# A change to a kernel

A Trainium2 kernel in raw Bass. Each change is traced through the code before it is run; then its result is given, and at the end why.

## The inputs

From the reference program:

~~~python
kernel_name = 'mk_prb_d1_jaxref_r8_f1d0d9'
~~~

The reference program's inputs, by name, type and shape:

~~~text
L0_attn_hidden_states: float32 [8, 256, 256]
L0_attn_w_qkvz: float32 [256, 12288]
L0_attn_w_ba: float32 [256, 64]
L0_attn_conv_w: float32 [8192, 1, 4]
L0_attn_dt_bias: float32 [32]
L0_attn_A_log: float32 [32]
L0_attn_norm_w: float32 [128]
L0_attn_w_out: float32 [4096, 256]
L0_ffn_W_up: float32 [1024, 256]
L0_ffn_b_up: float32 [1024]
L0_ffn_W_down: float32 [128, 1024]
L0_ffn_b_down: float32 [128]
L0_ffn_W_q: float32 [1024, 128]
L0_ffn_keys: float32 [8, 45, 2, 64]
L0_ffn_down_embed: float32 [2048, 128]
L0_ffn_up_embed: float32 [2048, 256]
~~~

## The kernel

This version passes the check below. Parts that the changes do not touch are left out, as marked.

~~~python
from contextlib import ExitStack
import numpy as np
import concourse.bass as bass
from concourse import mybir
F32 = mybir.dt.float32
U32 = mybir.dt.uint32
ALU = mybir.AluOpType
ACT = mybir.ActivationFunctionType
AX_X = mybir.AxisListType.X
P = 128
D = 256
KD = D // P
TILES = 16
HEADS = 16
R = 2
# ... lines 16 to 22 stand in the diff
LOADS = 16 * 11
NK = 45
K = 8
ROW = P + D
BL = 16
NB = P // BL
# ... lines 29 to 35 stand in the diff
    def level(n):
        off = (p // (2 * n) == j // (2 * n)) & (p // n == j // n + 1)
        return np.eye(P) - off
    eye = np.broadcast_to(np.eye(BL).reshape(1, BL * BL), (P, BL * BL))
# ... lines 40 to 44 left out
def program(nc, x, wkq, wvz, ckq, cvv, woh, wba, dtb, alog, nw, wup, bup, wdn, bdn, wq, keys, table, consts, out):
    ctx = ExitStack()
    with ctx:
# ... lines 48 to 51 left out
        ps = ctx.enter_context(nc.psum_tensor("ps", [P, 8, 512], F32))
# ... lines 53 to 62 left out
        def mask(c, n=1):
            m = cst[:, c * P:(c + 1) * P]
            return m if n == 1 else m.unsqueeze(1).broadcast_to([P, n, P])
# ... lines 66 to 77 left out
        gathered = sem("gathered")
# ... lines 79 to 93 left out
        sm = {n: sem(n) for n in names}
# ... lines 95 to 97 left out
        class Step:
            def __init__(self, eng, s):
                self.eng, self.s, self.n = eng, s, 0
            def did(self, ins):
                ins.then_inc(self.s, 1)
                self.n += 1
                return self.n
            def wait(self, n=None):
                self.eng.wait_ge(self.s, self.n if n is None else n)
# ... lines 107 to 112 left out
        place = {"u": 0}
        def at(name, n):
            return place["u"] * per[name] + n
        def last(name, n=None):
            return (place["u"] - 1) * per[name] + (per[name] if n is None else n)
        def end_pass(eng, n):
            eng.drain().then_inc(arrived, 1)
            eng.wait_ge(go, n + 1)
            eng.sem_inc(resumed)
# ... lines 122 to 124 left out
        N = 4 * P
# ... lines 126 to 168 left out
        ss = sb("ss", [P, 2, 4])
        rk2 = sb("rk2", [P, 4])
        km = sb("km", [P, 4, P])
        kq = sb("kq", [P, 4, P])
        DT = sb("DT", [P, TASKS, P])
        bk = sb("bk", [NB * TASKS, BL, BL])
        xr = sb("xr", [NB * TASKS, BL, BL])
        xrT = sb("xrT", [NB * TASKS, BL, BL])
# ... lines 177 to 191 left out
        E = sb("E", [P, TASKS, P])
        Y = E
        RV = sb("RV", [P, TASKS, P])
        Kd = sb("Kd", [P, 2, R, P])
        S = sb("S", [P, 2, R * P])
# ... lines 197 to 207 left out
        KCH, QCH = 0, 1
        def task(b, c, r):
            return (2 * b + c) * R + r
# ... lines 211 to 213 left out
        def _(sp):
# ... lines 215 to 229 left out
            def clear(n):
                sp.wait_ge(arrived, 4 * n + 4)
                sp.sem_inc(passed)
                sp.sem_clear(range(nums[0], nums[-1] + 1)).then_inc(go, 1)
            def load_kq(h):
                sp.dma_start(Wkq[:, :, :], wkq[bass.ds(h, 1), :, :, :].rearrange("a p k c -> p (a k) c")).then_inc(sm["w_kq"], 16)
                sp.dma_start(cwkq[:, :, :], ckq[bass.ds(h, 1), :, :, :].rearrange("a p k c -> p (a k) c")).then_inc(sm["w_kq"], 16)
            def load_wo(h):
                sp.dma_start(wo[:, :, :], woh[bass.ds(h, 1), :, :, :].rearrange("a p k c -> p (a k) c")).then_inc(sm["wo_in"], 16)
            def one_pass(f, nx, b):
                if place["u"]:
# ... lines 241 to 246 stand in the diff
                if b is not None:
                    load_wo((b + HEADS - 1) % HEADS)
                for g in range(2):
                    sp.wait_ge(sm["at_v"], at("at_v", g + 1))
                    sp.dma_start(matrices(0, g), AT2[nx][:, 4 * g:4 * g + 4, :]).then_inc(sm["blocks_out"], 16)
# ... lines 252 to 258 stand in the diff
                sp.wait_ge(sm["inv_out"], at("inv_out", 32))
                if b is not None:
                    sp.wait_ge(sm["xt_t"], at("xt_t", 2))
                for g in range(2):
# ... lines 263 to 269 stand in the diff
                    sp.wait_ge(sm["wo_in"], at("wo_in", 16))
            with sp.Fori(0, GROUPS) as g:
                clear(g)
            load_kq(0)
            sp.wait_ge(sm["w_kq"], at("w_kq", 32))
            clear(GROUPS)
            sp.wait_ge(zeroed, 2)
            for s, src in enumerate((X16, XT16)):
                sp.dma_start(matrices(1 + s), src[:, :, :]).then_inc(loaded, 16)
# ... lines 279 to 293 stand in the diff
                sp.wait_ge(sm["acc_v"], at("acc_v", b + 1))
                sp.dma_start(o[:, t:t + 2, :], acc[:, t:t + 2, :]).then_inc(s_out, 16)
# ... lines 296 to 298 left out
        def _(pe):
            mm = pe.matmul
            pe.wait_ge(loaded_x, 32)
            with pe.Fori(0, GROUPS) as g:
                pe.wait_ge(sm["xn_v"], 4)
                for k in range(KD):
                    for t in range(4):
                        done = pe.transpose(ps[:, k, t * P:(t + 1) * P], xn[:, t, k * P:(k + 1) * P], ident)
                    done.then_inc(sm["xT_t"], 1)
                pe.wait_ge(sm["xT_s"], 2)
                pe.wait_ge(loaded_up, 48)
                for t in range(4):
                    for k in range(KD):
                        done = mm(ps[:, 2, t * 64:t * 64 + 64], xTg[:, k, t * P:(t + 1) * P], wba_sb[:, k, :],
                                  start=k == 0, stop=k == KD - 1)
                done.then_inc(sm["ba_t"], 1)
                for c in range(8):
                    if c >= 2:
                        pe.wait_ge(sm["up_s"], c - 1)
                    for k in range(KD):
                        done = mm(ps[:, 3 + c % 2, :], wup_sb[:, k, c * P:(c + 1) * P], xTg[:, k, :],
# ... lines 320 to 334 left out
                for t in range(4):
                    done = pe.transpose(ps[:, 2, t * P:(t + 1) * P], h2T[:, t * P:(t + 1) * P], ident)
                done.then_inc(sm["tr_t"], 1)
                pe.wait_ge(sm["q_s"], 8)
                for t in range(4):
                    if t:
                        pe.wait_ge(sm["sim_s"], 2 * t)
                    for j in range(8):
                        done = mm(ps[:, 6 + j // 4, (j % 4) * 90:(j % 4) * 90 + 90], qTg[:, j, t * P:(t + 1) * P],
# ... lines 344 to 349 left out
            mm(ps[:, 0, :], mask(C_LE), gall, start=True, stop=True).then_inc(sm["x_t"], 1)
            mm(ps[:, 1, :], mask(C_GT), gall, start=True, stop=True).then_inc(sm["x_t"], 1)
            end_pass(pe, GROUPS)
            def finish_transposes():
                for g in range(2):
                    pe.wait_ge(sm["y_p"], at("y_p", g + 1))
                    for a in range(4 * g, 4 * g + 4):
                        done = pe.transpose(ps[:, 2 + g, (a % 4) * P:(a % 4 + 1) * P], xg[:, a, :], ident)
                    done.then_inc(sm["yt_t"], 1)
            def finish_out(g):
                pe.wait_ge(sm["wo_in"], at("wo_in", 16))
                pe.wait_ge(sm["yT_s"], at("yT_s", g + 1))
                for c in range(2):
                    for r in range(R):
                        done = mm(ps[:, 2 + g, c * D:(c + 1) * D], yT[:, task(g, c, r), :], wo[:, r, :],
# ... lines 365 to 371 stand in the diff
                    bank = (7, 6, 7, 6, 7, 6)[u]
                    if u < 4:
                        w = Wkq[:, :, u * P:(u + 1) * P] if u < 2 else Wvz[:, :, (u - 2) * P:(u - 1) * P]
                        for k in range(KD):
                            done = mm(ps[:, bank, :], w[:, k, :], xnT[:, k, bass.ds(pn * N, N)], start=k == 0, stop=k == KD - 1)
                    else:
                        for t in range(2 * (u - 4), 2 * (u - 4) + 2):
                            for k in range(KD):
                                done = mm(ps[:, bank, (t % 2) * 256:(t % 2) * 256 + 256], xb[:, k, t * P:(t + 1) * P],
                                          Wvz[:, k, 2 * P:4 * P], start=k == 0, stop=k == KD - 1)
                    done.then_inc(sm["proj_t"], 1)
                def differences(g):
                    mm(ps[:, 7 - g, :], mask(C_GT), gm[:, 4 * g:4 * g + 4, :].rearrange("p a i -> p (a i)"),
                       start=True, stop=True).then_inc(sm["diff_t"], 1)
                def products(w, bank):
                    pe.wait_ge(sm["silu_s"], at("silu_s", w + 1))
                    for t in range(4):
                        done = mm(ps[:, bank, t * P:(t + 1) * P], qkv[:, KCH, t * P:(t + 1) * P],
                                  qkv[:, w, t * P:(t + 1) * P], start=True, stop=True)
                    done.then_inc(sm["kk_t"], 1)
                def squares(w, bank):
                    pe.wait_ge(sm["sq_s"], at("sq_s", w + 1))
                    for t in range(4):
                        done = mm(ps[:, bank, t:t + 1], sq[:, w, t * P:(t + 1) * P], ones[:, 0:1], start=True, stop=True)
                    done.then_inc(sm["ss_t"], 1)
                def level_E(lv):
                    src = X16 if lv == 0 else X
                    for g in range(2):
                        if lv:
                            pe.wait_ge(sm["x_s"], at("x_s", 2 * (lv - 1) + g + 1))
                        for a in range(4 * g, 4 * g + 4):
                            done = mm(ps[:, g, (a % 4) * P:(a % 4 + 1) * P], AT_b[:, a, :], src[:, a, :], start=True, stop=True)
                        done.then_inc(sm["e_t"], 1)
                def level_X(lv, g):
# ... lines 406 to 411 left out
                    if lv < len(LEVELS) - 1:
                        for a in range(4 * g, 4 * g + 4):
                            done = mm(ps[:, 2 + g, (a % 4) * P:(a % 4 + 1) * P], src[:, a, :], E[:, a, :], start=True, stop=True)
                        done.then_inc(sm["x_t"], 1)
                    if lv == 0 and place["u"] and g == 0:
                        pe.wait_ge(sm["qs_s"], last("qs_s"))
                    if lv == 0:
                        pe.wait_ge(sm["xg_v"], at("xg_v", 2))
                    for a in range(4 * g, 4 * g + 4):
                        done = mm(ps[:, 4 + g, (a % 4) * P:(a % 4 + 1) * P], E[:, a, :], src[:, a, :], start=True, stop=True)
                    done.then_inc(sm["xt_t"], 1)
                def four(bank, c, lhs, rhs):
                    for b in range(2):
                        for r in range(R):
                            a, o = task(b, c, r), (2 * b + r) * P
                            done = mm(ps[:, bank, o:o + P], lhs(b, r, a), rhs[:, a, :], start=True, stop=True)
# ... lines 428 to 459 stand in the diff
                    level_E(2)
                    for t in range(4):
                        for r in range(R):
                            o = ((t % 2) * R + r) * P
                            done = pe.transpose(ps[:, 2 + t // 2, o:o + P], qkv_b[:, 2 + r, t * P:(t + 1) * P], ident)
                        if t % 2:
                            done.then_inc(sm["v_t"], 1)
                    pe.wait_ge(sm["e_v"], at("e_v", 5))
# ... lines 468 to 490 stand in the diff
                    if place["u"]:
# ... lines 492 to 500 stand in the diff
                        for b in range(2):
                            t = 2 * b + 1
                            done = mm(ps[:, bank, b * 256:b * 256 + 256], qkv_b[:, w, t * P:(t + 1) * P], S[:, b, :], start=True, stop=True)
                        done.then_inc(sm["ks_t"], 1)
# ... lines 505 to 524 stand in the diff
        @block.scalar
        def _(act):
            A = act.activation
            act.wait_ge(loaded_up, 48)
            with act.Fori(0, GROUPS) as g:
# ... lines 530 to 563 left out
            end_pass(act, GROUPS)
            def squares(c):
                for b in range(2):
                    for r in range(R):
                        a = task(b, c, r)
                        A(yT[:, a, :], xg[:, a, :], ACT.Square, accum_out=sumsq[:, a:a + 1]).then_inc(sm["sumsq_s"], 1)
            def finish():
# ... lines 571 to 577 stand in the diff
                    act.wait_ge(sm["proj_t"], at("proj_t", u + 1))
                    if u == 2:
                        act.wait_ge(sm["w_vz"], at("w_vz", 32))
                    if u >= 2:
                        act.wait_ge(sm["conv_v"], at("conv_v", u - 1))
                    elif place["u"]:
                        act.wait_ge(sm["conv_v"], last("conv_v", u + 3))
                    bank = (7, 6, 7, 6)[u]
                    w = cwkq[:, u, 3:4] if u < 2 else cwv[:, u - 2, 3:4]
                    A(raw[:, u % 2, :], ps[:, bank, :], ACT.Copy).then_inc(sm["tap_s"], 1)
                    A(qkv[:, u, :], ps[:, bank, :], ACT.Copy, scale=w).then_inc(sm["tap_s"], 1)
                def silu(u):
                    act.wait_ge(sm["conv_v"], at("conv_v", u + 1))
                    A(qkv[:, u, :], qkv[:, u, :], ACT.Silu).then_inc(sm["silu_s"], 1)
                    if u < 2:
                        act.wait_ge(sm["silu_s"], at("silu_s", u + 1))
                        A(sq[:, u, :], qkv[:, u, :], ACT.Square).then_inc(sm["sq_s"], 1)
                def silu_z(n):
                    act.wait_ge(sm["proj_t"], at("proj_t", 5 + n))
                    A(z[:, 2 * n:2 * n + 2, :], ps[:, 7 - n, :].rearrange("p (t c) -> p t c", t=2), ACT.Silu).then_inc(sm["z_s"], 1)
                def four_tiles(dst, g, bank):
                    return A(dst[:, 4 * g:4 * g + 4, :], ps[:, bank, :].rearrange("p (a i) -> p a i", a=4), ACT.Copy)
# ... lines 600 to 602 left out
                def take_XT(lv, g):
                    act.wait_ge(sm["xt_t"], at("xt_t", 2 * lv + g + 1))
# ... lines 605 to 611 stand in the diff
                    act.wait_ge(sm["dot_v"], at("dot_v", 1))
# ... lines 613 to 635 stand in the diff
                    for t in range(4):
                        if t % 2 == 0:
                            act.wait_ge(sm["v_t"], at("v_t", t // 2 + 1))
                        A(RV[:, R * t:R * t + R, :], ps[:, 2 + t // 2, (t % 2) * 256:(t % 2) * 256 + 256].rearrange("p (r d) -> p r d", r=R),
                          ACT.Copy, scale=knorm_b[:, t:t + 1]).then_inc(sm["rv_s"], 1)
                    act.wait_ge(sm["v_t"], at("v_t", 3))
                    for b in range(2):
                        for r in range(R):
                            a = task(b, 0, r)
# ... lines 645 to 659 stand in the diff
                        for r in range(R):
                            a = task(b, 1, r)
                            A(QS[:, b, r * P:(r + 1) * P], ps[:, 5, (2 * b + r) * P:(2 * b + r + 1) * P], ACT.Copy,
                              scale=cols_b[:, 1, a:a + 1]).then_inc(sm["qs_s"], 1)
# ... lines 664 to 679 stand in the diff
        @block.gpsimd
        def _(pool):
# ... lines 682 to 689 left out
            with pool.Fori(0, GROUPS) as g:
# ... lines 691 to 694 left out
            def finish():
                pool.wait_ge(sm["rms_v"], at("rms_v", 1))
                pool.tensor_tensor(rms[:, :], rms[:, :], minus_half, ALU.pow).then_inc(sm["rms_p"], 1)
                pool.wait_ge(sm["rms_p"], at("rms_p", 1))
                for g in range(2):
                    pool.tensor_tensor(xg[:, 4 * g:4 * g + 4, :], xg[:, 4 * g:4 * g + 4, :],
                                       rms[:, 4 * g:4 * g + 4].unsqueeze(2).broadcast_to([P, 4, P]), ALU.mult).then_inc(sm["y_p"], 1)
            def gate_sums(f, calls=1):
                pool.tensor_copy(gn[:, :].rearrange("p (t r) -> p t r", t=4),
                                 gates[:, 3, bass.ds(4 * (f // HEADS), 4), bass.ds(R * (f % HEADS), R)]).then_inc(sm["gn_p"], 1)
                pool.wait_ge(sm["gn_p"], at("gn_p", calls))
                for g in range(2):
                    pool.tensor_tensor(gm[:, 4 * g:4 * g + 4, :], mask(C_LE, 4),
                                       gn[:, 4 * g:4 * g + 4].unsqueeze(2).broadcast_to([P, 4, P]), ALU.mult).then_inc(sm["gm_p"], 1)
# ... lines 709 to 711 left out
            def gather(k0):
                pool.wait_ge(sm["pick_p"], at("pick_p", 1))
                for k in range(k0, k0 + K // 2):
                    for s in range(2):
                        m = K * s + k
# ... lines 717 to 722 stand in the diff
                    pool.wait_ge(sm["inv_out"], last("inv_out"))
                pool.tensor_copy(cols2[nx][:, :, :].rearrange("p q (t r) -> p q t r", t=4),
# ... lines 725 to 731 stand in the diff
                pool.tensor_copy(h2c[:, :], h2_all[:, bass.ds(f // 4, 1), :].rearrange("p a c -> p (a c)"))
                gather(0)
                if n is not None:
                    finish()
                    pool.wait_ge(sm["mix_v"], at("mix_v", 1))
                gather(K // 2)
                pool.wait_ge(sm["ssk_v"], at("ssk_v", 2))
                pool.tensor_tensor(norm2[nx][:, :], ss[:, :, :].rearrange("p w t -> p (w t)"), both, ALU.pow).then_inc(sm["norm_p"], 1)
                pool.wait_ge(sm["exp_done"], at("exp_done", 2))
                pool.wait_ge(sm["kq_v"], at("kq_v", 1))
                for g in range(2):
# ... lines 743 to 748 stand in the diff
            pool.memset(xg[:, :, :], 0.0).then_inc(zeroed, 1)
            pool.memset(sumsq[:, :], 0.0).then_inc(zeroed, 1)
            pool.memset(QS[:, :, :], 0.0).then_inc(zeroed, 1)
            pool.memset(z2[1][:, :, :], 0.0).then_inc(zeroed, 1)
            pool.memset(norm2[1][:, :], 0.0).then_inc(zeroed, 1)
# ... lines 754 to 768 stand in the diff
            dve.wait_ge(loaded_x, 32)
            dve.wait_ge(s_ones, 5)
            def search(st, tile, t):
# ... lines 772 to 774 left out
                st.wait()
# ... lines 776 to 881 left out
            def mean_square():
                dve.wait_ge(sm["sumsq_s"], at("sumsq_s", 4))
                V.tensor_scalar(rms[:, :], sumsq[:, :], 1.0 / P, 1e-6, ALU.mult, ALU.add).then_inc(sm["rms_v"], 1)
            def add_outputs(last_p):
                for b in range(2):
                    dve.wait_ge(sm["out_t"], at("out_t", b + 1))
                    o = acc[:, bass.ds(4 * last_p + 2 * b, 2), :].rearrange("p a d -> p (a d)")
                    V.tensor_tensor(o, o, ps[:, 2 + b, :], ALU.add).then_inc(sm["acc_v"], 1)
            def gated(c, src, rq, z):
                for b in range(2):
                    t = 2 * b + c
                    V.scalar_tensor_tensor(out=xg[:, R * t:R * t + R, :].rearrange("p r d -> p (r d)"), in0=src[:, b * 256:b * 256 + 256],
                                           scalar=rq[:, t:t + 1], in1=z[:, t, :], op0=ALU.mult, op1=ALU.mult).then_inc(sm["xg_v"], 1)
            def second_outputs(st, nx):
                qs = QS[:, :, :].rearrange("p b d -> p (b d)")
# ... lines 897 to 903 stand in the diff
                def level(lv, g):
                    dve.wait_ge(sm["e_t"], at("e_t", 2 * lv + g + 1))
                    V.tensor_tensor(E[:, 4 * g:4 * g + 4, :], ps[:, g, :].rearrange("p (a i) -> p a i", a=4), mask(C_MS + lv, 4), ALU.mult)\
                        .then_inc(sm["e_v"], 1)
                def tap(u, d):
                    if d == 1:
                        dve.wait_ge(sm["tap_s"], at("tap_s", 2 * u + 2))
                    else:
                        st.wait(taps[u, d - 1])
# ... lines 913 to 920 left out
                def triangle(g):
                    dve.wait_ge(sm["exp_done"], at("exp_done", g + 1))
                    for a in range(4 * g, 4 * g + 4):
                        st.did(V.scalar_tensor_tensor(out=AT[:, a, :], in0=km[:, a // R, :], scalar=scol[:, a:a + 1], in1=DT[:, a, :],
                                                      op0=ALU.mult, op1=ALU.mult))
                    st.wait()
                    V.tensor_tensor(AT[:, 4 * g:4 * g + 4, :], AT[:, 4 * g:4 * g + 4, :], mask(C_ID, 4), ALU.add).then_inc(sm["at_v"], 1)
# ... lines 928 to 930 left out
                def expert_mix(k0, k1):
                    for k in range(k0, k1):
                        for s in range(2):
# ... lines 934 to 941 left out
                            else:
                                st.wait(sums[s])
                                sums[s] = st.did(V.scalar_tensor_tensor(out=mix[:, s, :], in0=rows[:, m, P:ROW], scalar=zc[:, 1, m:m + 1],
                                                                        in1=mix[:, s, :], op0=ALU.mult, op1=ALU.add))
                def eliminate(j0, j1):
                    for j in range(j0, j1):
                        o = outer[:, 0:(BL - 1 - j) * (j + 1)].rearrange("n (i c) -> n i c", c=j + 1)
                        if j:
                            st.wait(last_row[0])
                        made = st.did(V.tensor_tensor(o, bk[:, j, j + 1:BL].unsqueeze(2).broadcast_to([NB * TASKS, BL - 1 - j, j + 1]),
                                                      xr[:, j:j + 1, 0:j + 1].broadcast_to([NB * TASKS, BL - 1 - j, j + 1]), ALU.mult))
# ... lines 953 to 958 stand in the diff
                    dve.wait_ge(gathered, 256 * n + 256)
                    for k in range(16):
                        expert_dot(k)
                    st.wait()
                    pr = prob_all[:, bass.ds(n // 4, 1), bass.ds((n % 4) * 16, 16)].rearrange("p a c -> p (a c)")
                    V.tensor_tensor(zc[:, 0, :], dot[:, :], pr, ALU.mult).then_inc(sm["dot_v"], 1)
                    if place["u"]:
                        dve.wait_ge(sm["o1_t"], last("o1_t"))
                        dve.wait_ge(sm["qs_s"], last("qs_s"))
                        dve.wait_ge(sm["z_s"], last("z_s"))
                        dve.wait_ge(sm["norm_p"], last("norm_p"))
                        dve.wait_ge(sm["mt_p"], last("mt_p"))
                    second_outputs(st, nx)
                    level(0, 0)
# ... lines 973 to 1036 stand in the diff
                        for r in range(R):
# ... lines 1038 to 1061 stand in the diff
    import concourse.bacc as bacc
    from concourse.bass_utils import run_bass_kernel_spmd
# ... lines 1064 to 1067 left out
    KDIM = HEADS * P
    cq, ck, cv = cwt[:KDIM].reshape(HEADS, 1, P, 4), cwt[KDIM:2 * KDIM].reshape(HEADS, 1, P, 4), cwt[2 * KDIM:].reshape(HEADS, R, P, 4)
    wh = a["L0_attn_w_qkvz"].reshape(KD, P, HEADS, 6, P).transpose(2, 1, 0, 3, 4)
    ba = a["L0_attn_w_ba"].reshape(D, HEADS, 2, R)
# ... lines 1072 to 1097 left out
~~~

## The check

Each version is built for the chip and then run in the instruction-level simulator with its race detector on. The run must end, and the outputs must be finite and agree with the reference within bounds. A version can fail by a data race, a semaphore race, a deadlock, NaN or inf, wrong values, a read of memory that it has not written, or a refusal by the build. The simulator fills memory that was never written with NaN and refuses most reads of bytes that still belong to an earlier tile. The race detector takes semaphore waits and drains, with what follows from them, as order. Queue order serves between TensorE's matmuls and transposes, except in the row-tile case below; on another engine it does not order a compute instruction's write after an earlier compute instruction's read, whatever the distance. It also counts as data races, when nothing orders them, two engines on one PSUM bank and 32-partition quadrant, reads included; two matmuls from different row tiles of one tiling mode into one bank and quadrant; and two Pool instructions in which different Q7 cores both read or both write the same 16 partitions, the cores being counted from each operand's start partition. A wait on an engine's compute instruction covers its earlier compute instructions. Most reads of SBUF or PSUM bytes last written under another tensor's name are refused, padding included.

## Change 1, to the kernel above

~~~diff
--- before.py
+++ after.py
@@ -16,7 +16,6 @@
 VH = HEADS * R
 TASKS = 8
 PASSES = 64
-U = 8
 GROUPS = 4
 C = 1024
 EH = 8
@@ -29,7 +28,6 @@
 LEVELS = [16, 32, 64]
 C_ID, C_LE, C_GT, C_SU, C_EYE, C_MS = 0, 1, 2, 3, 4, 6
 NC = C_MS + len(LEVELS)
-FIRST = GROUPS + 2
 def constants():
     i = np.arange(P)
     p, j = i[:, None], i[None, :]
@@ -241,6 +239,9 @@
                     sp.wait_ge(sm["proj_t"], last("proj_t"))
                     sp.wait_ge(sm["conv_v"], last("conv_v"))
                     sp.wait_ge(sm["out_t"], last("out_t"))
+                if f is None:
+                    load_wo((b + HEADS - 1) % HEADS)
+                    return
                 sp.dma_start(Wvz[:, :, :], wvz[bass.ds(f % HEADS, 1), :, :, :].rearrange("a p k c -> p (a k) c")).then_inc(sm["w_vz"], 16)
                 sp.dma_start(cwv[:, :, :], cvv[bass.ds(f % HEADS, 1), :, :, :].rearrange("a p k c -> p (a k) c")).then_inc(sm["w_vz"], 16)
                 sp.dma_start(xb[:, :, :], xnT[:, :, bass.ds((f // HEADS) * N, N)]).then_inc(sm["xb_in"], 16)
@@ -252,7 +253,8 @@
                 sp.wait_ge(sm["blocks_out"], at("blocks_out", 32))
                 sp.dma_start(bk[:, :, :], diagonal(0)).then_inc(sm["blocks_in"], 16)
                 sp.wait_ge(sm["conv_v"], at("conv_v", 2))
-                load_kq(((f + 1) % PASSES) % HEADS)
+                if f + 1 < PASSES:
+                    load_kq((f + 1) % HEADS)
                 sp.wait_ge(sm["elim_v"], at("elim_v", 1))
                 for s, src in enumerate((xr, xrT)):
                     sp.dma_start(diagonal(1 + s), src[:, :, :]).then_inc(sm["inv_out"], 16)
@@ -263,7 +265,8 @@
                     for s, dst in enumerate((X16, XT16)):
                         sp.dma_start(dst[:, 4 * g:4 * g + 4, :], matrices(1 + s, g)).then_inc(sm["inv_in"], 16)
                 sp.wait_ge(sm["inv_in"], at("inv_in", 64))
-                sp.wait_ge(sm["w_kq"], at("w_kq", 32))
+                if f + 1 < PASSES:
+                    sp.wait_ge(sm["w_kq"], at("w_kq", 32))
                 sp.wait_ge(sm["w_vz"], at("w_vz", 32))
                 sp.wait_ge(sm["xb_in"], at("xb_in", 16))
                 if b is not None:
@@ -279,15 +282,15 @@
             sp.wait_ge(loaded, LOADS + 32)
             one_pass(0, 0, None)
             clear(GROUPS + 1)
-            with sp.Fori(0, PASSES // U) as group:
-                for u in range(U):
-                    place["u"] = u
-                    it = U * group + u
-                    one_pass((it + 1) % PASSES, 1 - u % 2, it)
-                clear(group + FIRST)
-            place["u"] = 0
+            for n in range(PASSES):
+                place["u"] = n
+                one_pass(n + 1 if n + 1 < PASSES else None, 1 - n % 2, n)
+            place["u"] = PASSES
+            sp.wait_ge(sm["out_t"], last("out_t"))
             load_wo(HEADS - 1)
             o = out.rearrange("(t p) d -> p t d", p=P)
+            sp.wait_ge(sm["mix_v"], last("mix_v"))
+            sp.wait_ge(sm["acc_v"], last("acc_v"))
             sp.dma_start(o[:, 0:TILES - 4, :], acc[:, 0:TILES - 4, :]).then_inc(s_out, 16)
             for b in range(2):
                 t = TILES - 4 + 2 * b
@@ -365,7 +368,8 @@
                                   start=r == 0, stop=r == R - 1)
                 done.then_inc(sm["out_t"], 1)
             def one_pass(f, nx, back):
-                pn = f // HEADS
+                front = f is not None
+                pn = f // HEADS if front else None
                 qkv, AT = qkv2[nx], AT2[nx]
                 qkv_b, AT_b, MT_b = qkv2[1 - nx], AT2[1 - nx], MT2[1 - nx]
                 def projection(u):
@@ -428,32 +432,36 @@
                     return done
                 if not back:
                     pe.wait_ge(sm["gm_p"], at("gm_p", 2))
-                if place["u"]:
+                if place["u"] and front:
                     pe.wait_ge(sm["gm_p"], last("gm_p"))
                     pe.wait_ge(sm["z_s"], last("z_s", 1))
-                differences(0)
-                if place["u"]:
+                if front:
+                    differences(0)
+                if place["u"] and front:
                     pe.wait_ge(sm["z_s"], last("z_s"))
-                differences(1)
+                if front:
+                    differences(1)
                 if place["u"]:
                     pe.wait_ge(sm["inv_in"], last("inv_in"))
                     pe.wait_ge(sm["ys1_v"], last("ys1_v"))
                 if back:
                     level_E(0)
-                if place["u"]:
+                if place["u"] and front:
                     pe.wait_ge(sm["w_kq"], last("w_kq"))
-                pe.wait_ge(sm["exp_done"], at("exp_done", 1))
-                projection(0)
+                if front:
+                    pe.wait_ge(sm["exp_done"], at("exp_done", 1))
+                    projection(0)
                 if back:
                     level_X(0, 0)
                     level_X(0, 1)
                     level_E(1)
-                pe.wait_ge(sm["exp_done"], at("exp_done", 2))
-                products(0, 6)
-                pe.wait_ge(sm["tap_s"], at("tap_s", 2))
-                squares(0, 7)
-                pe.wait_ge(sm["km_v"], at("km_v", 1))
-                projection(1)
+                if front:
+                    pe.wait_ge(sm["exp_done"], at("exp_done", 2))
+                    products(0, 6)
+                    pe.wait_ge(sm["tap_s"], at("tap_s", 2))
+                    squares(0, 7)
+                    pe.wait_ge(sm["km_v"], at("km_v", 1))
+                    projection(1)
                 if back:
                     level_X(1, 0)
                     level_X(1, 1)
@@ -468,23 +476,26 @@
                     for b in range(2):
                         done = pe.transpose(ps[:, 0, b * P:(b + 1) * P], qkv_b[:, KCH, 2 * b * P:(2 * b + 1) * P], ident)
                     done.then_inc(sm["v_t"], 1)
-                pe.wait_ge(sm["ssk_v"], at("ssk_v", 1))
-                products(1, 7)
-                pe.wait_ge(sm["tap_s"], at("tap_s", 4))
-                squares(1, 6)
+                if front:
+                    pe.wait_ge(sm["ssk_v"], at("ssk_v", 1))
+                    products(1, 7)
+                    pe.wait_ge(sm["tap_s"], at("tap_s", 4))
+                    squares(1, 6)
                 if back:
                     level_X(2, 0)
                     level_X(2, 1)
-                pe.wait_ge(sm["w_vz"], at("w_vz", 32))
-                pe.wait_ge(sm["kq_v"], at("kq_v", 1))
-                projection(2)
+                if front:
+                    pe.wait_ge(sm["w_vz"], at("w_vz", 32))
+                    pe.wait_ge(sm["kq_v"], at("kq_v", 1))
+                    projection(2)
                 if back:
                     pe.wait_ge(sm["xt_s"], at("xt_s", 6))
                     pe.wait_ge(sm["rv_s"], at("rv_s", 8))
                     four(1, 0, lambda b, r, a: XT[:, a, :], RV).then_inc(sm["y0_t"], 1)
                     finish_transposes()
-                pe.wait_ge(sm["ssk_v"], at("ssk_v", 2))
-                projection(3)
+                if front:
+                    pe.wait_ge(sm["ssk_v"], at("ssk_v", 2))
+                    projection(3)
                 if back:
                     pe.wait_ge(sm["ys0_v"], at("ys0_v", 2))
                     four(0, 0, lambda b, r, a: Kd[:, b, r, :], Y).then_inc(sm["s_t"], 1)
@@ -492,9 +503,10 @@
                         pe.wait_ge(sm["mt_p"], last("mt_p"))
                     four(4, 0, lambda b, r, a: MT_b[:, a, :], Y).then_inc(sm["o0_t"], 1)
                     finish_out(0)
-                pe.wait_ge(sm["xb_in"], at("xb_in", 16))
-                pe.wait_ge(sm["tap_s"], at("tap_s", 6))
-                projection(4)
+                if front:
+                    pe.wait_ge(sm["xb_in"], at("xb_in", 16))
+                    pe.wait_ge(sm["tap_s"], at("tap_s", 6))
+                    projection(4)
                 if back:
                     pe.wait_ge(sm["S_s"], at("S_s", 1))
                     for w, bank in ((KCH, 1), (QCH, 5)):
@@ -505,20 +517,21 @@
                     finish_out(1)
                     pe.wait_ge(sm["r1_v"], at("r1_v", 4))
                     four(0, 1, lambda b, r, a: XT[:, a, :], RV).then_inc(sm["y1_t"], 1)
-                pe.wait_ge(sm["tap_s"], at("tap_s", 8))
-                projection(5)
+                if front:
+                    pe.wait_ge(sm["tap_s"], at("tap_s", 8))
+                    projection(5)
                 if back:
                     pe.wait_ge(sm["ys1_v"], at("ys1_v", 2))
                     pe.wait_ge(sm["xg_v"], at("xg_v", 4))
                     four(4, 1, lambda b, r, a: MT_b[:, a, :], Y).then_inc(sm["o1_t"], 1)
+            place["u"] = 0
             one_pass(0, 0, False)
             end_pass(pe, GROUPS + 1)
-            with pe.Fori(0, PASSES // U) as group:
-                for u in range(U):
-                    place["u"] = u
-                    one_pass((U * group + u + 1) % PASSES, 1 - u % 2, True)
-                end_pass(pe, group + FIRST)
-            place["u"] = 0
+            for n in range(PASSES):
+                place["u"] = n
+                one_pass(n + 1 if n + 1 < PASSES else None, 1 - n % 2, True)
+            place["u"] = PASSES
+            pe.wait_ge(sm["acc_v"], last("acc_v"))
             finish_transposes()
             finish_out(0)
             finish_out(1)
@@ -571,7 +584,7 @@
                 for g in range(2):
                     act.wait_ge(sm["yt_t"], at("yt_t", g + 1))
                     A(yT[:, 4 * g:4 * g + 4, :], ps[:, 2 + g, :].rearrange("p (a i) -> p a i", a=4), ACT.Copy, scale=nwc[:, 0:1]).then_inc(sm["yT_s"], 1)
-            def one_pass(nx, back):
+            def one_pass(nx, front, back):
                 qkv, z = qkv2[nx], z2[nx]
                 knorm_b, cols_b = knorm2[1 - nx], cols2[1 - nx]
                 def take(u):
@@ -605,7 +618,7 @@
                     four_tiles(XT, g, 4 + g).then_inc(sm["xt_s"], 1)
                 if place["u"]:
                     act.wait_ge(sm["mt_p"], last("mt_p"))
-                for g in range(2):
+                for g in range(2 if front else 0):
                     act.wait_ge(sm["diff_t"], at("diff_t", g + 1))
                     A(DT[:, 4 * g:4 * g + 4, :], ps[:, 7 - g, :].rearrange("p (a i) -> p a i", a=4), ACT.Exp).then_inc(sm["exp_done"], 1)
                 if back:
@@ -613,23 +626,28 @@
                     A(zc[:, 1, :], zc[:, 0, :], ACT.Silu).then_inc(sm["silu_e"], 1)
                 if place["u"]:
                     act.wait_ge(sm["ks_t"], last("ks_t"))
+                if place["u"] and front:
                     act.wait_ge(sm["w_kq"], last("w_kq"))
-                take(0)
+                if front:
+                    take(0)
                 if back:
                     take_X(0, 0)
                     take_XT(0, 0)
                     take_X(0, 1)
-                silu(0)
+                if front:
+                    silu(0)
                 if back:
                     take_XT(0, 1)
                     act.wait_ge(sm["xg_v"], at("xg_v", 2))
                     squares(1)
-                take(1)
+                if front:
+                    take(1)
                 if back:
                     for g in range(2):
                         take_X(1, g)
                         take_XT(1, g)
-                silu(1)
+                if front:
+                    silu(1)
                 if place["u"]:
                     act.wait_ge(sm["norm_p"], last("norm_p"))
                 if back:
@@ -645,15 +663,18 @@
                             A(Kd[:, b, r, :], ps[:, 0, b * P:(b + 1) * P], ACT.Copy, scale=cols_b[:, 2, a:a + 1]).then_inc(sm["rv_s"], 1)
                     take_XT(2, 0)
                     take_XT(2, 1)
-                take(2)
+                if front:
+                    take(2)
                 if back:
                     finish()
-                take(3)
+                if front:
+                    take(3)
                 if back:
                     act.wait_ge(sm["s_t"], at("s_t", 1))
                     A(S[:, :, :], ps[:, 0, :].rearrange("p (b d) -> p b d", b=2), ACT.Copy).then_inc(sm["S_s"], 1)
-                silu(2)
-                silu_z(0)
+                if front:
+                    silu(2)
+                    silu_z(0)
                 if back:
                     act.wait_ge(sm["ks_t"], at("ks_t", 2))
                     for b in range(2):
@@ -664,16 +685,16 @@
                     act.wait_ge(sm["out_t"], at("out_t", 2))
                     act.wait_ge(sm["xg_v"], at("xg_v", 4))
                     squares(0)
-                silu(3)
-                silu_z(1)
-            one_pass(0, False)
+                if front:
+                    silu(3)
+                    silu_z(1)
+            place["u"] = 0
+            one_pass(0, True, False)
             end_pass(act, GROUPS + 1)
-            with act.Fori(0, PASSES // U) as group:
-                for u in range(U):
-                    place["u"] = u
-                    one_pass(1 - u % 2, True)
-                end_pass(act, group + FIRST)
-            place["u"] = 0
+            for n in range(PASSES):
+                place["u"] = n
+                one_pass(1 - n % 2, n + 1 < PASSES, True)
+            place["u"] = PASSES
             act.wait_ge(sm["xg_v"], at("xg_v", 2))
             squares(1)
             finish()
@@ -717,6 +738,9 @@
                         pool.indirect_dma_start(rows[:, m, :], None, table[:, :],
                                                 bass.IndirectOffsetOnAxis(ap=pick[:, m:m + 1], axis=0)).then_inc(gathered, 16)
             def one_pass(f, nx, n):
+                if f is None:
+                    finish()
+                    return
                 hn, pn = f % HEADS, f // HEADS
                 if place["u"]:
                     pool.wait_ge(sm["qs_s"], last("qs_s"))
@@ -725,7 +749,8 @@
                                  gates[:, 0:3, bass.ds(4 * pn, 4), bass.ds(R * hn, R)]).then_inc(sm["cols_p"], 1)
                 pool.tensor_copy(xr[:, :, :].rearrange("n j i -> n (j i)"), cst[0:NB * TASKS, C_EYE * P:(C_EYE + 2) * P]).then_inc(sm["zero_p"], 1)
                 pool.wait_ge(sm["diff_t"], at("diff_t", 2))
-                gate_sums((f + 1) % PASSES, 2 if n is None else 1)
+                if f + 1 < PASSES:
+                    gate_sums(f + 1, 2 if n is None else 1)
                 if n is not None:
                     pool.wait_ge(sm["e_v"], at("e_v", 3))
                 picks(f)
@@ -743,6 +768,7 @@
                     pool.tensor_tensor(MT2[nx][:, 4 * g:4 * g + 4, :].rearrange("p (t r) i -> p t r i", r=R),
                                        kq[:, 2 * g:2 * g + 2, :].unsqueeze(2).broadcast_to([P, 2, R, P]),
                                        DT[:, 4 * g:4 * g + 4, :].rearrange("p (t r) i -> p t r i", r=R), ALU.mult).then_inc(sm["mt_p"], 1)
+            place["u"] = 0
             gate_sums(0)
             for buf in (X16, XT16):
                 pool.memset(buf[:, :, :], 0.0).then_inc(zeroed, 1)
@@ -754,15 +780,12 @@
             pool.wait_ge(zeroed, 7)
             one_pass(0, 0, None)
             end_pass(pool, GROUPS + 1)
-            with pool.Fori(0, PASSES // U) as group:
-                for u in range(U):
-                    place["u"] = u
-                    it = U * group + u
-                    one_pass((it + 1) % PASSES, 1 - u % 2, it)
-                end_pass(pool, group + FIRST)
-            place["u"] = 0
+            for n in range(PASSES):
+                place["u"] = n
+                one_pass(n + 1 if n + 1 < PASSES else None, 1 - n % 2, n)
+            place["u"] = PASSES
             finish()
-            pool.wait_ge(gathered, 256 * (PASSES + 1))
+            pool.wait_ge(gathered, 256 * PASSES)
         @block.vector
         def _(dve):
             V = dve
@@ -897,7 +920,7 @@
                 st.did(V.tensor_tensor(qs, ps[:, 4, :], qs, ALU.add))
                 st.wait()
                 gated(1, qs, rq2[nx], z2[nx])
-            def one_pass(nx, n, st):
+            def one_pass(nx, n, st, front=True):
                 back = n is not None
                 qkv, AT, cols, scol, neg = qkv2[nx], AT2[nx], cols2[nx], scol2[nx], neg2[nx]
                 z_b, scol_b, neg_b, rq_b = z2[1 - nx], scol2[1 - nx], neg2[1 - nx], rq2[1 - nx]
@@ -953,6 +976,33 @@
                         st.wait(made)
                         v = xr[:, j + 1:BL, 0:j + 1]
                         last_row[0] = st.did(V.tensor_tensor(v, v, o, ALU.subtract))
+                def strict_part():
+                    dve.wait_ge(sm["kk_t"], at("kk_t", 1))
+                    V.tensor_tensor(km[:, :, :], ps[:, 6, :].rearrange("p (t i) -> p t i", t=4), mask(C_SU, 4), ALU.mult).then_inc(sm["km_v"], 1)
+                    dve.wait_ge(sm["ss_t"], at("ss_t", 1))
+                    V.tensor_scalar(ss[:, 1, :], ps[:, 7, 0:4], 1e-6, None, ALU.add).then_inc(sm["ssk_v"], 1)
+                    dve.wait_ge(sm["ssk_v"], at("ssk_v", 1))
+                    st.did(V.reciprocal(rk2[:, :], ss[:, 1, :]))
+                    dve.wait_ge(sm["cols_p"], at("cols_p", 1))
+                    st.did(V.tensor_scalar(neg[:, :], cols[:, 1, :], -1.0, None, ALU.mult))
+                    st.wait()
+                    V.tensor_tensor(scol[:, :].rearrange("p (t r) -> p t r", t=4), cols[:, 0, :].rearrange("p (t r) -> p t r", t=4),
+                                    rk2[:, :].unsqueeze(2).broadcast_to([P, 4, R]), ALU.mult).then_inc(sm["s_v"], 1)
+                    dve.wait_ge(sm["s_v"], at("s_v", 1))
+                    dve.wait_ge(sm["km_v"], at("km_v", 1))
+                    triangle(0)
+                    triangle(1)
+                def causal_part():
+                    dve.wait_ge(sm["kk_t"], at("kk_t", 2))
+                    V.tensor_tensor(kq[:, :, :], ps[:, 7, :].rearrange("p (t i) -> p t i", t=4), mask(C_LE, 4), ALU.mult).then_inc(sm["kq_v"], 1)
+                    dve.wait_ge(sm["ss_t"], at("ss_t", 2))
+                    V.tensor_scalar(ss[:, 0, :], ps[:, 6, 0:4], float(P), P * 1e-6, ALU.mult, ALU.add).then_inc(sm["ssk_v"], 1)
+                def scaled_y(c, bank, ready, done):
+                    dve.wait_ge(sm[ready], at(ready, 1))
+                    for b in range(2):
+                        a = task(b, c, 0)
+                        V.tensor_tensor(Y[:, a:a + R, :], ps[:, bank, b * 256:b * 256 + 256].rearrange("p (r d) -> p r d", r=R),
+                                        scol_b[:, a:a + R].unsqueeze(2).broadcast_to([P, R, P]), ALU.mult).then_inc(sm[done], 1)
                 taps, sums, last_row = {}, [0, 0], [0]
                 if back:
                     total = acc[:, bass.ds(n // 4, 1), :].rearrange("p a d -> p (a d)")
@@ -973,64 +1023,48 @@
                     level(0, 1)
                     dve.wait_ge(sm["silu_e"], at("silu_e", 1))
                     expert_mix(0, 3)
-                for d in (1, 2, 3):
-                    tap(0, d)
+                if front:
+                    for d in (1, 2, 3):
+                        tap(0, d)
                 if back:
                     expert_mix(3, 4)
                     level(1, 0)
                     level(1, 1)
-                dve.wait_ge(sm["kk_t"], at("kk_t", 1))
-                V.tensor_tensor(km[:, :, :], ps[:, 6, :].rearrange("p (t i) -> p t i", t=4), mask(C_SU, 4), ALU.mult).then_inc(sm["km_v"], 1)
-                dve.wait_ge(sm["ss_t"], at("ss_t", 1))
-                V.tensor_scalar(ss[:, 1, :], ps[:, 7, 0:4], 1e-6, None, ALU.add).then_inc(sm["ssk_v"], 1)
-                dve.wait_ge(sm["ssk_v"], at("ssk_v", 1))
-                st.did(V.reciprocal(rk2[:, :], ss[:, 1, :]))
-                dve.wait_ge(sm["cols_p"], at("cols_p", 1))
-                st.did(V.tensor_scalar(neg[:, :], cols[:, 1, :], -1.0, None, ALU.mult))
-                st.wait()
-                V.tensor_tensor(scol[:, :].rearrange("p (t r) -> p t r", t=4), cols[:, 0, :].rearrange("p (t r) -> p t r", t=4),
-                                rk2[:, :].unsqueeze(2).broadcast_to([P, 4, R]), ALU.mult).then_inc(sm["s_v"], 1)
-                dve.wait_ge(sm["s_v"], at("s_v", 1))
-                dve.wait_ge(sm["km_v"], at("km_v", 1))
-                triangle(0)
-                triangle(1)
+                if front:
+                    strict_part()
                 if back:
                     mean_square()
-                for d in (1, 2, 3):
-                    tap(1, d)
+                if front:
+                    for d in (1, 2, 3):
+                        tap(1, d)
                 if back:
                     level(2, 0)
                     level(2, 1)
                     expert_mix(4, 6)
-                dve.wait_ge(sm["kk_t"], at("kk_t", 2))
-                V.tensor_tensor(kq[:, :, :], ps[:, 7, :].rearrange("p (t i) -> p t i", t=4), mask(C_LE, 4), ALU.mult).then_inc(sm["kq_v"], 1)
-                dve.wait_ge(sm["ss_t"], at("ss_t", 2))
-                V.tensor_scalar(ss[:, 0, :], ps[:, 6, 0:4], float(P), P * 1e-6, ALU.mult, ALU.add).then_inc(sm["ssk_v"], 1)
+                if front:
+                    causal_part()
                 if back:
                     expert_mix(6, 8)
                     st.wait()
                     V.tensor_tensor(total, mix[:, 0, :], mix[:, 1, :], ALU.add).then_inc(sm["mix_v"], 1)
-                dve.wait_ge(sm["blocks_in"], at("blocks_in", 16))
-                dve.wait_ge(sm["zero_p"], at("zero_p", 1))
-                eliminate(0, 5)
-                def scaled_y(c, bank, ready, done):
-                    dve.wait_ge(sm[ready], at(ready, 1))
-                    for b in range(2):
-                        a = task(b, c, 0)
-                        V.tensor_tensor(Y[:, a:a + R, :], ps[:, bank, b * 256:b * 256 + 256].rearrange("p (r d) -> p r d", r=R),
-                                        scol_b[:, a:a + R].unsqueeze(2).broadcast_to([P, R, P]), ALU.mult).then_inc(sm[done], 1)
+                if front:
+                    dve.wait_ge(sm["blocks_in"], at("blocks_in", 16))
+                    dve.wait_ge(sm["zero_p"], at("zero_p", 1))
+                    eliminate(0, 5)
                 if back:
                     scaled_y(0, 1, "y0_t", "ys0_v")
-                eliminate(5, 11)
+                if front:
+                    eliminate(5, 11)
                 if back:
                     dve.wait_ge(sm["yt_t"], at("yt_t", 2))
                     dve.wait_ge(sm["o0_t"], at("o0_t", 1))
                     gated(0, ps[:, 4, :], rq_b, z_b)
-                eliminate(11, BL - 1)
-                st.wait()
-                V.tensor_copy(xrT[:, :, :], xr[:, :, :].rearrange("n i c -> n c i")).then_inc(sm["elim_v"], 1)
-                for d in (1, 2, 3):
-                    tap(2, d)
+                if front:
+                    eliminate(11, BL - 1)
+                    st.wait()
+                    V.tensor_copy(xrT[:, :, :], xr[:, :, :].rearrange("n i c -> n c i")).then_inc(sm["elim_v"], 1)
+                    for d in (1, 2, 3):
+                        tap(2, d)
                 if back:
                     dve.wait_ge(sm["ks_t"], at("ks_t", 1))
                     for b in range(2):
@@ -1038,24 +1072,27 @@
                             a = task(b, 1, r)
                             V.scalar_tensor_tensor(out=RV[:, a, :], in0=ps[:, 1, (2 * b + r) * P:(2 * b + r + 1) * P], scalar=neg_b[:, a:a + 1],
                                                    in1=RV[:, a, :], op0=ALU.mult, op1=ALU.add).then_inc(sm["r1_v"], 1)
-                for d in (1, 2):
-                    tap(3, d)
+                if front:
+                    for d in (1, 2):
+                        tap(3, d)
                 if back:
                     scaled_y(1, 0, "y1_t", "ys1_v")
-                tap(3, 3)
-                if back:
-                    add_outputs(((n + PASSES - 1) % PASSES) // HEADS)
+                if front:
+                    tap(3, 3)
+                if back:
+                    add_outputs((n + PASSES - 1) % PASSES // HEADS)
+            place["u"] = 0
             V.tensor_scalar(ps[:, 4, :], mask(C_ID, 4), 0.0, None, ALU.mult)
             one_pass(0, None, Step(dve, sm["step_v"]))
             end_pass(dve, GROUPS + 1)
-            with dve.Fori(0, PASSES // U) as group:
-                st = Step(dve, sm["step_v"])
-                for u in range(U):
-                    place["u"] = u
-                    one_pass(1 - u % 2, U * group + u, st)
-                end_pass(dve, group + FIRST)
-            place["u"] = 0
-            second_outputs(Step(dve, sm["step_v"]), 1)
+            st = Step(dve, sm["step_v"])
+            for n in range(PASSES):
+                place["u"] = n
+                one_pass(1 - n % 2, n, st, n + 1 < PASSES)
+            place["u"] = PASSES
+            dve.wait_ge(sm["o1_t"], last("o1_t"))
+            dve.wait_ge(sm["qs_s"], last("qs_s"))
+            second_outputs(st, 1)
             mean_square()
             add_outputs(TILES // 4 - 1)
 def kernel(**inputs):
~~~

### Trace

1. Hunks in order.
   - `U` and `FIRST` are removed.
   - SP: pass 63 has `f is None`, so it runs only `load_wo` and returns. `load_kq` and its `w_kq` wait are dropped at f=63. The Fori of 8 groups becomes 64 unrolled passes, and the tail waits on `out_t`, `mix_v` and `acc_v`.
   - PE: `front` guards sit around `differences`, `projection`, `products` and `squares` (banks 6 and 7). The tail waits on `acc_v`.
   - Act: guards on Exp, `take`, `silu` and `silu_z`.
   - Pool: pass 63 is only `finish()`, `gate_sums` is guarded, and the final `gathered` wait becomes 256*64.
   - DVE: front code is moved into helpers and guarded, one `Step` serves all passes, and the tail waits on `o1_t` and `qs_s`.
   - `place["u"]` is set to 0 per engine, then 0..63, then 64.

2. Counts without clears. `at` gives `u*per + n` and `last` gives `(u-1)*per + per`. With out_t at 2 per pass, pass 0 reaches 2, pass 8 waits `last` = 16, and pass 63 waits 126 and ends at 128. The old loop cleared at pass 8 and skipped the `if place["u"]` waits there. The new one takes them, exactly as passes 1..7 did. Buffer parity `1 - n % 2` equals the old `1 - u % 2`, since 8 is even. The prologue's counts are still cleared by `clear(GROUPS + 1)`: arrived must reach 24, four engines times six end_pass calls.

3. Is `place["u"]` stale for an engine traced after another? SP leaves 64. PE, Act and DVE each set 0 before the prologue `one_pass`, and Pool sets it before `gate_sums(0)`. The printed group-loop waits use bare numbers (`sm["xn_v"], 4`, `sm["q_s"], 8`). Act lines 530 to 563, Pool 691 to 694 and DVE 776 to 881 are left out, so an `at` there cannot be excluded. The printed PE group code has none.

4. `Step`: it was rebuilt per group because step_v was cleared. It is now built once after `end_pass(dve, GROUPS + 1)`, with the semaphore at 0 and n at 0, and the tail reuses the same `st`. A fresh Step in the tail would have waited on low numbers; the reused one does not. The counts are consistent. The largest values stay moderate, while `gathered` already reached 256*65 = 16640.

5. Gate sums. In the prologue, `gate_sums(0)` and `gate_sums(1, 2)` run, then the clear. Pass 0 (f=1) runs `gate_sums(2)`, so gm_p = 2, and PE pass 1 waits `last` = 2. Pass 61 (f=62) makes the sums for 63, and PE in pass 62 waits 124. Pass 62 makes none, and PE pass 63 waits for none because `front` is false. Closed.

6. Weights. Pass n loads head n+2 for the next projection. Pass 62 has f=63 and does no `load_kq`, and the SP wait, the PE `last("w_kq")` and the Act `last("w_kq")` are all guarded. For `wo`, pass 63 loads (63+15)%16 = 14, the head of pass 62, after `last("out_t")` = 126. PE waits 64*16 = 1024. The tail waits out_t = 128 and then loads head 15; PE waits 64*16+16 = 1040. The second load cannot fill the first wait, because out_t 128 follows it on PE.

7. Gathers. The prologue gives 256 and passes 0..62 bring the total to 16384. DVE pass 63 waits 256*63+256 = 16384, and Pool's last wait is 256*64 = 16384. The old 65 would have hung; the new figure matches.

8. PE in pass 63. Does dropping `last("z_s")` expose `qkv_b`, written by Act's `silu(3)` of pass 62? The transposes of `qkv_b` come after `level_E(2)`, which waits x_s. That is incremented by Act's `take_X` of pass 63, later than `silu(3)`, and a wait covers earlier instructions. `AT_b` is covered by `last("inv_in")` through SP's at_v wait. Banks 6 and 7 have no writer in pass 63 or the tail. Banks 2 and 3: `add_outputs` of pass 62 comes before the DVE `level` instructions. Lines 406 to 411 of `level_X` are left out, but `E` has to be waited for there, and e_v covers the reads.

9. Cycle search in pass 63.
   - DVE `second_outputs` gives xg_v 2, and PE `level_E(0)` gives e_t.
   - DVE level 0 leads to PE `level_X(0)` and Act `take_X`/`take_XT`. Act first needs silu_e, which needs dot_v, and that is made before the levels.
   - Act `squares(1)` feeds `mean_square`, which feeds Pool `finish`. DVE reaches it after level(1,1), whose PE side needs only x_s 1 and 2.
   - PE `finish_transposes` needs y_p, which follows. Act `finish` gives yT_s for `finish_out(0)`.
   - ks_t, then r1_v, y1_t, ys1_v and o1_t follow. xg_v 4 comes from `gated(0)` after o0_t.
   
   No back wait needs a front increment of the same pass.

10. Pool's early `finish` in pass 63: could it touch `xg` too soon? It waits rms_v for u=63. On DVE that follows `gated(1)` and the wait for sumsq_s, so both the writes and Act's reads are done. The rewrite of `rms` is safe too: DVE waited yt_t 2 in pass 62, and yt_t follows y_p.

11. `E` and `Y` share bytes. Level 0 of pass n writes E after `last("o1_t")`. `scaled_y(0)` writes after y0_t, later on PE than `level_X(2)`. Removing the eliminations between them removes no wait that these need.

12. Tail, u=64. The old barrier is gone.
    - DVE waits o1_t and qs_s for all 64 passes, then `second_outputs(st, 1)`. Pass 63 has nx=0, so its back data is index 1. z2[1] and norm2[1] come from pass 62, and DVE waited z_s and norm_p in pass 63.
    - Act `squares(1)` writes yT after out_t 2 of pass 63, already waited before `squares(0)`.
    - sumsq was read by DVE before xg_v 4, which Act waited.
    - PE overwrites banks 2 and 3 only after acc_v = 128, so DVE's reads are finished.
    - Pool's y_p at 128+1 and 128+2 match the PE waits.

13. Output. SP stores tiles 0..11 after mix_v = 64 and acc_v = 128. The tail `add_outputs(3)` writes tiles 12..15 only. Those are stored after acc_v 129 and 130. `(n + PASSES - 1) % PASSES // HEADS` groups left to right, so it equals the old expression; n=0 gives 3 and n=63 gives 3. The tail add follows pass 63's add on the same tiles: the `st.wait()` in `second_outputs` waits on a later DVE instruction and so covers it.

14. Repeated acc updates across old group boundaries (7 to 8): the next pass takes `st.wait()` before its mix, as 1 to 2 did inside a group. Integer `bass.ds` operands already occur in the passing prologue and in `add_outputs(TILES // 4 - 1)`. In the last pass `pn` is None and never used, and Pool returns before `f % HEADS`.

15. Semaphore races from the missing clears: the next w_vz loads wait for proj_t and conv_v `last`, which follow the consumers' waits. New inv_out increments need elim_v, which needs zero_p, placed after Pool's `last("inv_out")` wait. New inv_in increments need xt_t 2, after PE's wait. All are ordered.

16. Weighing. No fault is found on the printed lines. The riskiest new access is the tail's write of banks 2 and 3 without the old barrier, closed by `pe.wait_ge(sm["acc_v"], last("acc_v"))`. Next is the `qkv_b` read without z_s, closed by x_s. What remains is the left-out setup code and `per`. The forecast is a pass.

Verdict before the run: it passes the check (chance of passing: 85 in 100).

### Result

The version passed the check. It also gave the right result on a Trainium2 chip.

## Why change 1 passed

A near version deadlocked:

~~~text
DeadlockException: Deadlock detected!
simulate(): machine quiescent with 22 timeline(s) still parked — deadlock:
  core 0 I-15338: parked on SemWait { wait: SyncWait { sync_type: semaphore, id: 188, ant_name: Some("mt_p"), wait_mode: sem_ge_imm, wait_value: Some(128), wait_reg: None }, receive_overhead_ns: 4 }
  core 0 I-21518: parked on SemWait { wait: SyncWait { sync_type: semaphore, id: 183, ant_name: Some("gn_p"), wait_mode: sem_ge_imm, wait_value: Some(65), wait_reg: None }, receive_overhead_ns: 35 }
[cut]
~~~

From that version to this one:

~~~diff
--- before.py
+++ after.py
@@ -525,4 +525,5 @@
                     pe.wait_ge(sm["xg_v"], at("xg_v", 4))
                     four(4, 1, lambda b, r, a: MT_b[:, a, :], Y).then_inc(sm["o1_t"], 1)
+            place["u"] = 0
             one_pass(0, 0, False)
             end_pass(pe, GROUPS + 1)
@@ -688,4 +689,5 @@
                     silu(3)
                     silu_z(1)
+            place["u"] = 0
             one_pass(0, True, False)
             end_pass(act, GROUPS + 1)
@@ -767,4 +769,5 @@
                                        kq[:, 2 * g:2 * g + 2, :].unsqueeze(2).broadcast_to([P, 2, R, P]),
                                        DT[:, 4 * g:4 * g + 4, :].rearrange("p (t r) i -> p t r i", r=R), ALU.mult).then_inc(sm["mt_p"], 1)
+            place["u"] = 0
             gate_sums(0)
             for buf in (X16, XT16):
@@ -1079,4 +1082,5 @@
                 if back:
                     add_outputs((n + PASSES - 1) % PASSES // HEADS)
+            place["u"] = 0
             V.tensor_scalar(ps[:, 4, :], mask(C_ID, 4), 0.0, None, ALU.mult)
             one_pass(0, None, Step(dve, sm["step_v"]))
~~~

`place` is one dictionary read while the waits are written, and SP's code is written first. This change makes SP end with `place["u"] = PASSES`, which is 64. The kernel before ended each engine's code with `place["u"] = 0`, which protected the next engine's prologue. Here the four added lines `place["u"] = 0` do so, before the prologues of PE, Act, Pool and DVE.

The near version lacks them, and its message fits. In Pool's `gate_sums(0)`, `at("gn_p", calls)` becomes 64*1+1 = 65, while one increment precedes the wait. In a prologue, `if place["u"]:` turns true and `last("mt_p")` becomes 63*2+2 = 128. The message names no engine for that wait; Act's is likely, since the printed PE and DVE waits on `mt_p` sit under `back`, false in the prologue. Neither count can be reached: the further increments of `gn_p` come later on Pool's own queue, and every increment of `mt_p` is made by Pool, which is parked in `gate_sums(0)` before the first of them.

The deciding rule comes from the code: a wait value must count the increments since the last clear. The message confirms it. The other ordering holds too: the tail waits `last("acc_v")` = 128 on PE before reusing banks 2 and 3, and Pool waits `256 * PASSES` = 16384, exactly what the prologue and passes 0 to 62 gather. The passing version also gave the right result on the chip; the near version on a chip: not run.

The trace in hindsight. Step 3 decided it: it asked whether `place["u"]` is stale for the next engine and closed on the resets, the very lines the near version lacks. It did not work out the counts 65 and 128. Recounts agree: arrived 24, gm_p 124, wo_in 1024 and 1040, gathered 16384, acc_v 129 and 130.

Step 3 left open an `at` in the unprinted group-loop parts, traced under 64 for Act, Pool and DVE; the same holds for PE's left-out lines 320 to 334 and 344 to 349, which it did not list. Step 8 relied on the unprinted `level_X` lines for the wait on `E`, and step 16 on the unprinted `per`. The result settles these doubts for this build and input; it does not show the unprinted lines.

To carry over. When a loop over passes is unrolled and wait counts come from a shared Python variable, follow its value from the end of one engine's code into the next engine's prologue, and compute the first wait there.
